# A change to a kernel

A Trainium2 kernel in raw Bass. Each change is traced through the code before it is run; then its result is given, and at the end why.

## The inputs

From the reference program:

~~~python
kernel_name = 'mk_adaln_d1_jaxref_r8_f4a0f6'
~~~

The reference program's inputs, by name, type and shape:

~~~text
L0_attn_x: float32 [2, 1024, 256]
L0_attn_Wq: float32 [256, 2048]
L0_attn_bq: float32 [2048]
L0_attn_Wk: float32 [256, 2048]
L0_attn_bk: float32 [2048]
L0_attn_Wv: float32 [256, 2048]
L0_attn_bv: float32 [2048]
L0_attn_Wo: float32 [2048, 256]
L0_attn_bo: float32 [256]
L0_ffn_wq_gate: int32 [704, 256]
L0_ffn_s_gate: float32 [704]
L0_ffn_wq_up: int32 [704, 256]
L0_ffn_s_up: float32 [704]
L0_ffn_wq_down: int32 [256, 704]
L0_ffn_s_down: float32 [256]
L0_c: float32 [2, 256]
L0_wmod: float32 [256, 1536]
~~~

## The kernel

This version passes the check below. Parts that the changes do not touch are left out, as marked.

~~~python
from contextlib import ExitStack
import numpy as np
import concourse.bass as bass
from concourse import mybir
F32 = mybir.dt.float32
F32R = mybir.dt.float32r
BF16 = mybir.dt.bfloat16
I32 = mybir.dt.int32
ALU = mybir.AluOpType
ACT = mybir.ActivationFunctionType
AX = mybir.AxisListType.X
P = 128
BATCH, SEQ, DIM = 2, 1024, 256
HEADS, DH = 16, 128
INNER = HEADS * DH
HID = 704
TOK = BATCH * SEQ
KT = DIM // P
NQ = SEQ // P
NTT = TOK // P
CH = 512
NCH = TOK // CH
HM = (HID + P - 1) // P
HLAST = HID - (HM - 1) * P
FULL = HM - 1
PAIRS = HEADS // 2
UNITS = 2 * BATCH
# ... lines 28 to 33 left out
COL_BQ, COL_BK, COL_BV = 0, HEADS, 2 * HEADS
COL_C = 3 * HEADS
COL_SG = COL_C + BATCH * KT
COL_SU = COL_SG + HM
COL_SD = COL_SU + HM
NCOLS = COL_SD + KT
SROWS = NCOLS - COL_SG
MOD_SA, MOD_CA, MOD_SB, MOD_CB, MOD_GA, MOD_GB = (KT * j for j in range(6))
LATE_PAIRS = [(which, p) for p in range(HM // 2) for which in range(2)]
DOWN_PAIRS = HM // 2
GU = 8
# ... lines 45 to 57 left out
T_FIRST = [sum(T_GROUPS[:s]) for s in range(NQ)]
T_UNIT = sum(T_GROUPS)
ALL_UNITS = PAIRS * UNITS
WQ, WK, WV, WO = range(4)
TENSOR_PLAN = """make:K0+ make:Q0+ scores:0 turn:6.0- turn:7.0- scores:1 scores:2 turn:7.1- make:P0- turn:0.0
        make:P1- scores:3 turn:1.0 make:W00- make:K1+ scores:4 turn:1.1 make:W01- turn:2.0 make:Q1+
        make:W10- scores:5 turn:3.0 make:W11- turn:3.1 make:V0 turn:4.0 scores:6 make:V1 turn:5.0 scores:7
        turn:5.1"""
SCALAR_PLAN = """out:K0+ exp:7- turn:6.0- exp:0 split:V out:Q0+ turn:7.0- turn:7.1- high:P0- turn:0.0 exp:1 exp:2
        high:P1- high:K0+ high:Q0+ turn:1.0 out:K1+ turn:1.1 split:K exp:3 turn:2.0 exp:4 out:Q1+ turn:3.0
        split:Q exp:5 turn:3.1 turn:4.0 high:V0 high:K1+ high:V1 turn:5.0 exp:6 split:O turn:5.1 high:Q1+"""
VECTOR_PLAN = """max:0 turn:6.0- turn:7.0- turn:7.1- max:1 low:P0- add:K0+ max:2 turn:0.0 add:Q0+ low:P1- max:3
        sum:W00- turn:1.0 max:4 sum:W01- turn:1.1 turn:2.0 sum:W10- max:5 turn:3.0 sum:W11- add:K1+ turn:3.1
        turn:4.0 max:6 low:V0 add:Q1+ low:V1 max:7 turn:5.0 turn:5.1"""
# ... lines 72 to 86 stand in the diff
        make:P1- scores:3 turn:1.0 make:W00- make:K1+ scores:4 turn:1.1 make:W01- turn:2.0 make:Q1+
        make:W10- scores:5 turn:3.0 make:W11- make:L0 turn:3.1 make:L1 turn:4.0 scores:6 make:L2 make:L3 turn:5.0 scores:7
        make:L4 turn:5.1 make:L5""",
    SCALAR_PLAN: """out:K0+ exp:7- turn:6.0- exp:0 out:Q0+ turn:7.0- turn:7.1- float:3 high:P0- turn:0.0 exp:1 exp:2
        high:P1- high:K0+ high:Q0+ turn:1.0 out:K1+ turn:1.1 exp:3 turn:2.0 exp:4 out:Q1+ turn:3.0
        exp:5 turn:3.1 out:L0 turn:4.0 out:L1 high:K1+ out:L2 turn:5.0 out:L3 exp:6 turn:5.1 out:L4 high:Q1+ out:L5""",
    VECTOR_PLAN: """largest:0 max:0 turn:6.0- turn:7.0- turn:7.1- max:1 low:P0- add:K0+ max:2 turn:0.0 add:Q0+ largest:1
        low:P1- max:3 sum:W00- turn:1.0 max:4 sum:W01- turn:1.1 turn:2.0 sum:W10- max:5 turn:3.0 sum:W11- add:K1+ turn:3.1
        turn:4.0 max:6 largest:2 add:Q1+ max:7 turn:5.0 turn:5.1"""}
# ... lines 96 to 105 left out
ENDING = {
# ... lines 107 to 116 left out
def unit_plan(plan, u):
    out = []
    last = {0: PLANS_0, ALL_UNITS - 3: UNIT_29, ALL_UNITS - 2: PLANS_30, ALL_UNITS - 1: PLANS_31, ALL_UNITS: ENDING}
    plan = last.get(u, {}).get(plan, plan)
    for token in plan.split():
        what, name = token.rstrip("+-").split(":")
        v = u + {"+": 1, "-": -1}.get(token[-1], 0)
        if what == "split":
            which = "QKVO".index(name)
# ... lines 126 to 136 stand in the diff
                out.append((what, v, ("qk", v, int(name[0] == "K"), int(name[1]))))
            elif v == ALL_UNITS and what in ("make", "out") and name[1] == "0":
                out.append((what, v, ("gate", "KQ".index(name[0]))))
        elif name[0] == "V":
            piece = ("v", 2 * (v // UNITS) + 1 + v % UNITS // 2, v % 2 * 2 + int(name[1]))
# ... lines 142 to 145 left out
        elif 0 <= v < ALL_UNITS:
            if name[0] == "P":
                out.append((what, v, ("pv", v, int(name[1]))))
            elif name[0] == "W":
                out.append((what, v, ("wo", v, int(name[1]), int(name[2]))))
# ... lines 151 to 153 left out
FIRST_QK = [("qk", 0, 1, 0), ("qk", 0, 0, 0), ("qk", 0, 1, 1), ("qk", 0, 0, 1)]
FIRST_V = [("v", 0, 0), ("v", 0, 1)]
BEFORE_LOOP = FIRST_QK + FIRST_V + [piece for what, _, piece in unit_plan(TENSOR_PLAN, 0) if what == "make"]
PIECES = FIRST_QK + FIRST_V + [piece for u in range(ALL_UNITS + 1) for what, _, piece in unit_plan(TENSOR_PLAN, u)
# ... lines 158 to 164 stand in the diff
        self.i = i
        self.units = range(first, last) if i is None else range(first + UNITS, last + UNITS)
    def work(self, plan):
        return [x for u in self.units for x in unit_plan(plan, u)]
    def count(self, n, per_round):
        return n if self.i is None else self.i * per_round + (n - per_round)
    def pieces(self, piece):
        return self.count(PIECE_AT[piece] + 1, PIECES_PER_PASS)
    def rank(self, piece, more=0):
        return self.count(RANK[piece] + more, PER_PASS[piece[0]])
    def bank(self, piece):
        return PIECE_AT[piece] % 2
# ... lines 177 to 179 left out
    def tiles(self, u, step):
# ... lines 181 to 187 left out
def build(nc, x, wq, bq, wk, bk, wv, bv, wo, bo, wq_gate, s_gate, wq_up, s_up, wq_down, s_down, c, wmod,
          cos, sin, out):
    with ExitStack() as ctx:
        def sem(name):
            return ctx.enter_context(nc.semaphore(name))
        base = (nc.sbuf_base + 31) // 32 * 32
        KB = 1024
        A_HTH, A_HTL, A_Y = 0, 16 * KB, 32 * KB
        A_QK, A_V, A_PT = 48 * KB, 80 * KB, 112 * KB
        A_W, A_ROPE, A_RAW, A_P, A_SMALL = 148 * KB, 172 * KB, 188 * KB, 194 * KB, 194 * KB + 512 * P_BLOCKS
        A_WO, A_O = A_W + 12 * KB, A_W + 16 * KB
        small_at = [A_SMALL]
        def at(name, offset, shape, dt):
            return nc.alloc_sbuf_tensor_at(name, shape, dt, offset=base + offset)
        def small(name, shape, dt):
            size = int(np.prod(shape[1:])) * (2 if dt == BF16 else 4)
            t = at(name, small_at[0], shape, dt)
            small_at[0] += (size + 31) // 32 * 32
            return t
# ... lines 207 to 230 left out
        cols = small("cols", [P, NCOLS], F32)
# ... lines 232 to 237 left out
        bn = small("bn", [P, NTT, 6], F32)
# ... lines 239 to 247 left out
        x_in = at("x_in", A_QK, [P, NTT, DIM], F32)
        wmod_a = at("wmod_a", A_QK + 24 * KB, [P, KT, 4, DIM], F32)
        xn = at("xn", A_PT, [P, NTT, DIM], F32)
        h32 = at("h32", A_PT + 28 * KB, [P, 4, CH], F32)
        wmod_g = at("wmod_g", A_V + 8 * KB, [P, KT, 2, DIM], F32)
        wo_all = at("wo_all", A_Y, [P, HEADS, DIM], F32)
        straight_b = at("straight_b", A_V + 24 * KB, [P, 2, CH], F32)
        swapped_b = at("swapped_b", A_V + 28 * KB, [P, 2, CH], F32)
        b_rows = at("b_rows", A_P, [3 * HEADS, P], F32)
# ... lines 257 to 262 stand in the diff
        int_rest = at("int_rest", A_HTL, [P, 2, HM - 4, DIM], I32)
        f_rest = at("f_rest", A_HTL, [P, 2, HM - 4, DIM], F32)
        int_down = at("int_down", A_RAW, [P, KT, HM * P], I32)
        f_down = at("f_down", A_RAW, [P, KT, HM * P], F32)
        wg_hi = at("wg_hi", A_ROPE, [P, KT, 2 * HID], F32R)
        wg_full = [at("gate_full", A_V, [P, KT, HM * P], F32), at("up_full", A_V + 16 * KB, [P, KT, FULL * P], F32)]
        wd_hi = at("wd_hi", A_W, [P, HM, DIM], F32R)
# ... lines 270 to 281 left out
        xn2 = [at("xn2_0", A_HTL + 4 * KB, [P, 4, DIM], F32), at("xn2_1", A_HTL + 12 * KB, [P, 4, DIM], F32),
               at("xn2_2", A_V + 24 * KB, [P, 4, DIM], F32), at("xn2_3", A_V + 28 * KB, [P, 4, DIM], F32)]
        gu = [at("gu_a", A_ROPE + 11 * KB, [P, 2, CH], F32), at("gu_b", A_PT + 32 * KB, [P, 2, CH], F32)]
        gu_hi = at("gu_hi", A_PT, [P, GU, CH], F32R)
        gu_lo = at("gu_lo", A_PT + 2 * KB * GU, [P, GU, CH], F32R)
        silu_g = at("silu_g", A_P + 4 * KB, [P, 2, CH], F32)
        guess = small("guess", [P, NTT], I32)
        shift_x2 = small("shift_x2", [P, NTT], F32)
        largest = small("largest", [P, 7], F32)
        largest_rest, largest_last = largest[:, 2:4], largest[:, 4:6]
# ... lines 292 to 297 stand in the diff
        ps_r = ctx.enter_context(nc.psum_tensor("ps_r", [P, 2, CH], F32))
        zeroed = sem("zeroed")
        bq_ready = sem("bq_ready")
# ... lines 301 to 304 left out
        s_rows_ready = sem("s_rows_ready")
        x_ready = [sem(f"x_ready{n}") for n in range(NCH)]
        wmod_a_ready = sem("wmod_a_ready")
        wmod_b_ready = sem("wmod_b_ready")
        tables_ready = sem("tables_ready")
        raw_ready = [sem(f"raw_{x}_ready") for x in ("wq", "wk", "wv", "wo")]
        wo_all_ready = sem("wo_all_ready")
        cols_turned = sem("cols_turned")
        cols_ready = sem("cols_ready")
        tanh_ready = sem("tanh_ready")
        silu_ready = sem("silu_ready")
        mod_made = sem("mod_made")
        mod_ready = sem("mod_ready")
        var_ready = sem("var_ready")
        root_ready = sem("root_ready")
        xn_ready = sem("xn_ready")
        xn_turned = sem("xn_turned")
        hhi_ready = sem("hhi_ready")
# ... lines 323 to 328 stand in the diff
        w_hi_ready = [sem(f"{x}_hi_ready") for x in ("wq", "wk", "wv", "wo")]
        w_ready = [sem(f"{x}_ready") for x in ("wq", "wk", "wv", "wo")]
        scores_ready = sem("scores_ready")
# ... lines 332 to 336 left out
        piece_made = sem("piece_made")
        y_added = sem("y_added")
        straight_ready = sem("straight_ready")
# ... lines 340 to 346 left out
        v_ready = sem("v_ready")
# ... lines 348 to 352 left out
        ints_ready = [sem(f"int_{x}_ready") for x in ("gate", "up", "rest", "down")]
# ... lines 354 to 360 left out
        wf_ready = [sem(f"f_{x}_ready") for x in ("gate", "up", "rest", "down")]
# ... lines 362 to 380 left out
        wmod_t = wmod.rearrange("(k p) (j d) -> p k j d", p=P, d=DIM)
# ... lines 382 to 385 left out
        MODS_AT = 2 * SROWS
# ... lines 387 to 411 left out
        def _(sp):
            def load_w(j, n):
                if j == WO:
                    src = wo_t[:, bass.ds(n * 2, 2), :]
                else:
                    src = w_t[j][:, :, bass.ds(n * 2 * DH, 2 * DH)]
                sp.dma_start(w_buffers[j][0], src).then_inc(raw_ready[j], 16)
            def load_x(n):
                sp.dma_start(x_in[:, 4 * n:4 * n + 4, :], x_t[:, 4 * n:4 * n + 4, :]).then_inc(x_ready[n], 16)
            def load_mod(j, part, done):
                sp.dma_start(wmod_a[:, :, j, :], wmod_t[:, :, part, :]).then_inc(done, 16)
            sp.dma_start(c_rows[:, :], c.rearrange("b (k p) -> (b k) p", p=P)).then_inc(c_ready, 16)
            load_x(0)
            load_x(1)
            load_mod(0, 0, wmod_a_ready)
            load_mod(1, 1, wmod_a_ready)
            for n, src in enumerate((bq, bk, bv)):
                sp.dma_start(b_rows[n * HEADS:n * HEADS + HEADS, :], src.rearrange("(h d) -> h d", d=DH))\
                    .then_inc(b_rows_ready, 16)
            load_w(WK, 0)
            load_w(WQ, 0)
            load_x(2)
            load_x(3)
# ... lines 435 to 440 stand in the diff
                sp.wait_ge(straight_ready, ps.rank(piece, 1))
                half = DH // 2
                for a, b in ((0, half), (half, 0)):
                    sp.dma_start(dst[a:a + half, q, :], src[b:b + half, q, :])\
                        .then_inc(first_swapped[RANK[piece]] if piece in FIRST_QK else swapped_ready[q], 16)
            def run(ps):
                for u in ps.units:
                    n = u // UNITS + 1
                    qk = [piece for what, _, piece in unit_plan(TENSOR_PLAN, u) if what == "make" and piece[0] == "qk"]
                    for piece in qk:
                        swap_halves(ps, piece)
                    if n < PAIRS and u % UNITS == 1:
                        for j, shared in ((WK, WK), (WQ, WQ), (WV, WO)):
                            sp.wait_ge(w_ready[shared], ps.passes(n))
                            load_w(j, ps.passes(n))
                    if n < PAIRS and u % UNITS == 2:
                        sp.wait_ge(w_ready[WV], ps.passes(n + 1))
# ... lines 458 to 474 stand in the diff
            sp.wait_ge(w_ready[WV], 1)
            load_w(WO, 0)
            run(Span(0, 1))
            with sp.Fori(0, LAST) as i:
                run(Span(1, 1 + UNITS, i))
            sp.wait_ge(piece_made, PIECE_AT[("qk", ALL_UNITS - 3, 0, 1)] + 1)
            for n, src in enumerate((wq_gate, wq_up)):
                sp.dma_start(int_main[n][:, :, :], src[0:4 * P, :].rearrange("(m p) d -> p m d", p=P))\
                    .then_inc(ints_ready[n], 16)
                sp.dma_start(int_rest[:, n, 0, :], src[4 * P:5 * P, :]).then_inc(ints_ready[2], 16)
                sp.dma_start(int_rest[0:HLAST, n, 1, :], src[5 * P:HID, :]).then_inc(ints_ready[2], 16)
            run(Span(ALL_UNITS - 3, ALL_UNITS - 2))
            for j in range(4):
                sp.wait_ge(w_ready[j], PAIRS)
            down_src = wq_down.rearrange("(k p) h -> p k h", p=P)
            sp.dma_start(int_down[:, :, 0:HID], down_src).then_inc(ints_ready[3], 16)
            sp.dma_start(int_down[:, :, HID:HM * P], down_src[:, :, FULL * P:HID]).then_inc(ints_ready[3], 16)
            run(Span(ALL_UNITS - 2, ALL_UNITS - 1))
            def load_x2(n):
                sp.dma_start(x2[:, 4 * n:4 * n + 4, :], x_t[:, 4 * n:4 * n + 4, :]).then_inc(x2_in_ready[n], 16)
            sp.wait_ge(scores_ready, (ALL_UNITS - 1) * NQ)
            load_x2(0)
            load_x2(1)
            sp.wait_ge(scores_ready, ALL_UNITS * NQ)
            load_x2(2)
            load_x2(3)
            for first, size in OUT_TILES:
                sp.wait_ge(out_ready, first + size)
                sp.dma_start(out_t[:, first:first + size, :], y[:, first:first + size, :]).then_inc(stored, 16)
            sp.wait_ge(stored, 16 * len(OUT_TILES))
# ... lines 505 to 510 stand in the diff
            pool.wait_ge(pool_chain, 2)
            pool.affine_select(out=ident[:, :], in_=ident[:, :], compare_op=ALU.not_equal, fill=1.0, base=0,
                               pattern=[[-1, P]], channel_multiplier=1).then_inc(consts_ready, 1)
# ... lines 514 to 519 left out
            def rotate(ps, piece):
                q, chunk = RANK[piece] % 2, piece[3]
                pool.wait_ge(swapped_ready[q], ps.count((RANK[piece] - 4) // 2 * 32 + 32, PER_PASS["qk"] // 2 * 32))
                cs = slice(chunk * CH, chunk * CH + CH)
                pool.tensor_tensor(swapped[:, q, :], swapped[:, q, :], sin_sb[:, cs], ALU.mult)
                pool.tensor_tensor(straight[:, q, :], straight[:, q, :], cos_sb[:, cs], ALU.mult).then_inc(rotated, 1)
            def qk_low(ps, piece):
                _, unit, which, chunk = piece
                if piece == ("qk", 1, 1, 0):
                    pool.wait_ge(mod_ready, 2)
# ... lines 530 to 537 left out
            for n, piece in enumerate(FIRST_QK):
                buf = rope_buffers(piece)[1][:, n % 2, :]
                pool.wait_ge(first_swapped[n], 32)
                pool.tensor_tensor(buf, buf, sin_sb[:, piece[3] * CH:piece[3] * CH + CH], ALU.mult).then_inc(rotated, 1)
            def run(ps):
                for what, x, piece in ps.work(POOL_PLAN):
# ... lines 544 to 547 left out
                    elif what == "bias":
                        pool.wait_ge(attn_bias_ready, 1)
                        pool.tensor_copy(y[:, 1:NTT, :], y[:, 0, None, :].broadcast_to([P, NTT - 1, DIM])).then_inc(y_added, 1)
# ... lines 551 to 556 left out
            def residual(n, half):
                part = (slice(None), slice(4 * n, 4 * n + 4), slice(None))
# ... lines 559 to 562 left out
                else:
                    pool.wait_ge(pool_chain, 3 + n)
                    pool.tensor_tensor(x2[part], x2[part], y[part], ALU.add).then_inc(x2_ready, 1)
# ... lines 566 to 579 left out
            def h2_low(n):
                pool.wait_ge(h2_hi_ready, n + 1)
                part = (slice(None), n % KT, slice(n // KT * CH, n // KT * CH + CH))
                pool.tensor_tensor(hT_lo[part], h2_at(n), hT_hi[part].bitcast(F32), ALU.subtract).then_inc(h2_ready, 1)
# ... lines 584 to 593 left out
            for n in range(NCH * HM):
# ... lines 595 to 602 left out
                low = gu_lo[:, n % GU, :]
                if size == HLAST:
                    low = gu_hi[HLAST:P, n % GU, :]
# ... lines 606 to 611 left out
        def _(act):
# ... lines 613 to 615 left out
            def qk_out(ps, piece):
                _, unit, which, _ = piece
                q = RANK[piece] % 2
                act.wait_ge(piece_made, ps.pieces(piece))
# ... lines 620 to 623 left out
                bias = (bq_s if which == 0 else cols[:, COL_BK:COL_BK + HEADS])[:, bass.ds(head, 1)]
                nc.scalar.activation(rope_buffers(piece)[0][:, q, :], ps_r[:, ps.bank(piece), :], ACT.Identity, bias=bias,
                                     scale=SCALE if which == 0 else 1.0).then_inc(straight_ready, 1)
            def gate_out(ps, piece):
                act.wait_ge(piece_made, ps.pieces(piece))
# ... lines 629 to 636 left out
            def v_high(ps, piece):
                _, pb, j = piece
                act.wait_ge(piece_made, ps.pieces(piece))
                nc.scalar.activation(v_hi[:, pb % BATCH, 2 * j:2 * j + 2, :],
                                     ps_r[:, ps.bank(piece), :].rearrange("p (t n) -> p t n", t=2),
                                     ACT.Copy).then_inc(v_hi_ready, 1)
            def o_high(ps, piece):
                act.wait_ge(piece_made, ps.pieces(piece))
                nc.scalar.activation(o_hi[:, piece[2], :], ps_r[:, ps.bank(piece), :], ACT.Copy).then_inc(o_hi_ready, 1)
            def col_out(first, size, n, src):
                act.wait_ge(cols_turned, n)
                nc.scalar.activation(cols[:, first:first + size], src[:, 0:size], ACT.Copy).then_inc(cols_ready, 1)
            def mod_out(n, src):
# ... lines 650 to 659 stand in the diff
                if t % 4 == 3:
                    ins.then_inc(xn_ready, 1)
            def roots(n, tiles):
                act.wait_ge(var_ready, n)
                nc.scalar.activation(root[:, tiles], var[:, tiles], ACT.Sqrt).then_inc(root_ready, 1)
            def h_out(n):
# ... lines 666 to 669 left out
                src, shift, gain = ps_t[:, n % 2, :], mod[:, k, b:b + 1], mod[:, KT + k, b:b + 1]
# ... lines 671 to 674 left out
            act.wait_ge(cols_ready, 1)
            nc.scalar.activation(tanh_c[:, :], cols[:, COL_C:COL_SG], ACT.Tanh, scale=0.5).then_inc(tanh_ready, 1)
            roots(1, slice(0, NTT // 2))
            act.wait_ge(mod_made, 1)
# ... lines 679 to 701 left out
            qk_high(first, FIRST_QK[1])
            v_high(first, ("v", 0, 2))
            whiten(12)
# ... lines 705 to 710 stand in the diff
            def turn_out(ps, u, step, j):
                k0, k1 = groups_of(ORDER[step])[j]
                act.wait_ge(turned, ps.groups(u, step, j + 1))
# ... lines 714 to 717 left out
            def exponentials(ps, u, step):
                t = ORDER[step]
                act.wait_ge(max_ready, ps.tiles(u, step + 1))
# ... lines 721 to 735 left out
            def late_out(ps, piece):
                which, first, size = late_span(piece[1])
                act.wait_ge(piece_made, ps.pieces(piece))
                src = ps_r[:, ps.bank(piece), 0:KT * size].rearrange("p (k h) -> p k h", k=KT)
# ... lines 740 to 742 left out
            def down_out(ps, piece):
                n, bank = piece[1], ps.bank(piece)
                act.wait_ge(piece_made, ps.pieces(piece))
                nc.scalar.activation(wd_full[:, 2 * n:2 * n + 2, :],
                                     ps_r[:, bank, :].rearrange("p (m d) -> p m d", m=2), ACT.Copy).then_inc(down_full, 1)
# ... lines 748 to 757 left out
            def h_piece_out(ps, piece):
                act.wait_ge(piece_made, ps.pieces(piece))
# ... lines 760 to 780 left out
            def split_weights(ps, j, n):
# ... lines 782 to 784 left out
                if used in PIECE_AT:
                    act.wait_ge(piece_made, ps.pieces(used))
                w_high(j)
            def do(ps, what, x, piece):
# ... lines 789 to 794 left out
                elif what == "xout":
# ... lines 796 to 799 left out
                    normal(*piece)
                elif what == "silu":
                    gate_silu(*piece)
# ... lines 803 to 810 stand in the diff
                for work in ps.work(SCALAR_PLAN):
                    do(ps, *work)
            run(Span(0, 1))
            with act.Fori(0, LAST) as i:
                run(Span(1, 1 + UNITS, i))
            run(Span(1 + LAST * UNITS, ALL_UNITS + 1))
# ... lines 817 to 826 left out
        def _(dve):
            linked = [0]
            def link(ins):
                linked[0] += 1
                ins.then_inc(dve_chain, 1)
                dve.wait_ge(dve_chain, linked[0])
            norms = [0]
            def norm(src, dst, tiles, tile_ready, done):
                moments(src, tiles, tile_ready)
                reciprocal_roots(tiles)
                normalise(src, dst, tiles, done)
            def moments(src, tiles, tile_ready):
                for t in tiles:
# ... lines 840 to 845 stand in the diff
                link(last)
                part = slice(tiles[0], tiles[-1] + 1)
                nc.vector.tensor_scalar(var[:, part], mv[:, part, 1], EPS, None, ALU.add).then_inc(var_ready, 1)
            def reciprocal_roots(tiles):
                part = slice(tiles[0], tiles[-1] + 1)
                norms[0] += 1
                dve.wait_ge(root_ready, norms[0])
                link(nc.vector.reciprocal(rstd[:, part], root[:, part]))
                link(nc.vector.tensor_tensor(newton[:, part], rstd[:, part], rstd[:, part], ALU.mult))
# ... lines 855 to 865 left out
            nc.vector.tensor_scalar(silu_c[:, :], silu_c[:, :], 0.5, None, ALU.mult).then_inc(silu_ready, 1)
            norm(x_in, lambda t: xn[:, t, :], range(NTT // 2), lambda n: dve.wait_ge(x_ready[n], 16), xn_ready)
            def gains(n):
                part = (slice(None), slice((MOD_CA, MOD_CB)[n], (MOD_CA, MOD_CB)[n] + KT), slice(None))
                dve.wait_ge(mod_ready, n + 1)
                nc.vector.tensor_scalar(mod[part], mod[part], 1.0, None, ALU.add).then_inc(gain_ready, 1)
            gains(0)
            dve.wait_ge(cols_ready, 2)
            nc.vector.tensor_scalar(bq_s[:, :], cols[:, COL_BQ:COL_BQ + HEADS], SCALE, None, ALU.mult).then_inc(bq_ready, 1)
            def h_low(n):
                dve.wait_ge(hhi_ready, n + 1)
# ... lines 877 to 886 stand in the diff
            def qk_add(ps, piece):
                q = RANK[piece] % 2
                here, there = rope_buffers(piece)
                dve.wait_ge(rotated, ps.rank(piece, 1))
                nc.vector.tensor_tensor(here[:, q, :], here[:, q, :], there[:, q, :], ALU.add).then_inc(qk_sum, 1)
            def v_low(ps, piece):
                _, pb, j = piece
                dve.wait_ge(v_hi_ready, ps.rank(piece, 1))
                part = (slice(None), pb % BATCH, slice(2 * j, 2 * j + 2), slice(None))
                nc.vector.tensor_tensor(v_lo[part], ps_r[:, ps.bank(piece), :].rearrange("p (t n) -> p t n", t=2),
                                        v_hi[part].bitcast(F32), ALU.subtract).then_inc(v_ready, 1)
# ... lines 898 to 911 left out
                    .then_inc(qk_ready, 1)
            dve.wait_ge(tables_ready, 32)
            first = Span(0, 0)
# ... lines 915 to 922 stand in the diff
            qk_add(first, FIRST_QK[2])
            first_low(1)
            v_low(first, ("v", 0, 2))
# ... lines 926 to 928 left out
            v_low(first, ("v", 0, 3))
            first_low(3)
            dve.wait_ge(mask_ready, 1)
            def bias_row(ps, piece):
                dve.wait_ge(piece_made, ps.pieces(piece))
# ... lines 934 to 939 stand in the diff
                gates, scaled = mod[:, MOD_GA:MOD_GB + KT, :], mod[:, MOD_GB:MOD_GB + KT, :]
                nc.vector.tensor_scalar(sign[:, :, :], gates, 0.0, 2.0, ALU.is_ge, ALU.mult)
                link(nc.vector.scalar_tensor_tensor(magnitude[:, :, :], gates, -1.0, gates, ALU.mult, ALU.max))
                link(nc.vector.tensor_scalar(magnitude[:, :, :], magnitude[:, :, :], 0.25, None, ALU.max))
                link(nc.vector.scalar_tensor_tensor(gates, sign[:, :, :], -1.0, magnitude[:, :, :], ALU.add, ALU.mult))
                nc.vector.tensor_tensor(scaled, scaled, cols[:, COL_SD:COL_SD + KT, None].broadcast_to([P, KT, BATCH]),
                                        ALU.mult).then_inc(gates_ready, 1)
# ... lines 947 to 954 left out
            def wo_add(ps, piece):
# ... lines 956 to 958 left out
                if j == 0:
                    nc.vector.reciprocal(inv_sum[:, u % 2, 4 * chunk:4 * chunk + 4],
                                         row_sum[:, u % 2, 4 * chunk:4 * chunk + 4]).then_inc(inv_ready, 1)
                    dve.wait_ge(inv_ready, ps.count(RANK[piece] // 2 + 1, PER_PASS["wo"] // 2))
                dve.wait_ge(piece_made, ps.pieces(piece))
                for s in range(2):
                    t = 4 * chunk + 2 * j + s
                    tt = unit_batch(u) * NQ + t
                    ins = nc.vector.scalar_tensor_tensor(
# ... lines 968 to 970 left out
            def x2_moments(n):
                tiles = range(4 * n, 4 * n + 4)
                dve.wait_ge(x2_ready, n + 1)
                for t in tiles:
                    last = nc.vector.bn_stats(bn[:, t, :], x2[:, t, :])
                link(last)
                for t in tiles:
                    last = nc.vector.bn_aggr(mv[:, t, :], bn[:, t, :])
                link(last)
                part = slice(tiles[0], tiles[-1] + 1)
                link(nc.vector.tensor_scalar(var[:, part], mv[:, part, 1], EPS, None, ALU.add))
            def x2_roots(n):
                part = slice(4 * n, 4 * n + 4)
# ... lines 984 to 993 left out
            def row_max(ps, u, step):
                t = ORDER[step]
                dve.wait_ge(scores_ready, ps.tiles(u, step + 1))
# ... lines 997 to 1015 left out
            def weights_width(ps, piece):
                dve.wait_ge(piece_made, ps.pieces(piece))
# ... lines 1018 to 1032 left out
            def do(ps, what, x, piece):
# ... lines 1034 to 1043 left out
                elif what == "width":
                    weights_width(ps, piece)
                elif what == "ffn":
                    gate_times_up(*piece)
                elif what == "xlow":
# ... lines 1049 to 1054 stand in the diff
                for work in ps.work(VECTOR_PLAN):
                    do(ps, *work)
            run(Span(0, 1))
            with dve.Fori(0, LAST) as i:
                run(Span(1, 1 + UNITS, i))
            run(Span(1 + LAST * UNITS, ALL_UNITS + 1))
            def finish(first, size, src):
                part = (slice(None), slice(first, first + size), slice(None))
                link(nc.vector.tensor_tensor(src, src, g_row[1][:, first // NQ, None, :].broadcast_to([P, size, DIM]), ALU.mult))
                ins = nc.vector.tensor_tensor(y[part], src, x2[part], ALU.add)
# ... lines 1065 to 1081 left out
        def _(pe):
# ... lines 1083 to 1093 left out
            def wait_bank(ps, piece):
                old = ps.before(piece)
                if old is None:
                    return
                if old[0] == "qk":
                    pe.wait_ge(straight_ready, ps.rank(old, 1))
                elif old[0] == "v":
                    pe.wait_ge(v_ready, ps.rank(old, 1))
                elif old[0] == "pv":
                    pe.wait_ge(o_ready, ps.rank(old, 1))
                elif old[0] == "gate":
                    pe.wait_ge(g_ready, ps.rank(old, 1))
                elif old[0] == "late":
                    pe.wait_ge(late_full, old[1] + 1)
                elif old[0] == "down":
                    pe.wait_ge(down_full, old[1] + 1)
                elif old[0] == "h":
# ... lines 1111 to 1118 stand in the diff
                    pe.wait_ge(y_added, ps.rank(old, 2))
            def w_at(j, k, first, size):
                return w_hi[:, j, k, first:first + size], w_lo[:, j, k, first:first + size]
            def h_at(k, first, size):
                return hT_hi[:, k, first:first + size], hT_lo[:, k, first:first + size]
            def make(ps, piece):
                wait_bank(ps, piece)
                dst = ps_r[:, ps.bank(piece), :]
                if piece[0] == "qk":
                    _, u, which, chunk = piece
                    if u % UNITS == 0 and chunk == 0:
                        pe.wait_ge(w_ready[which], ps.passes(u // UNITS + 1))
# ... lines 1131 to 1144 left out
                elif piece[0] == "pv":
                    _, u, chunk = piece
                    b, d0 = unit_batch(u), u % 2 * DH
                    if u % 2 == 0 and chunk == 0:
                        pe.wait_ge(v_ready, ps.rank(("v", u // 2, 3), 1))
# ... lines 1150 to 1158 left out
                elif piece[0] == "late":
                    which, first, size = late_span(piece[1])
                    pe.wait_ge(wf_ready[which if first < 4 * P else 2], 1)
                    for k in range(KT):
                        for h0 in range(0, size, P):
                            rows = min(P, size - h0)
                            ins = nc.tensor.transpose(dst[:, k * size + h0:k * size + h0 + rows],
                                                      f_at(which, (first + h0) // P)[0:rows, k * P:k * P + P],
                                                      ident[0:rows, 0:rows])
                elif piece[0] == "down":
                    pe.wait_ge(wf_ready[3], 1)
                    for m in (2 * piece[1], 2 * piece[1] + 1):
# ... lines 1171 to 1186 stand in the diff
                elif piece[0] == "h":
                    k, chunk = piece[1] % KT, piece[1] // KT
                    pe.wait_ge(xn2_ready, 4 * chunk + 4)
                    for t in range(4):
                        ins = nc.tensor.transpose(dst[:, t * P:t * P + P], xn2[chunk][:, t, k * P:k * P + P], ident[:, :])
                elif piece[0] == "gate":
                    pe.wait_ge(gates_ready, 1)
                    for b in range(BATCH):
                        for k in range(KT):
                            column = mod[:, (MOD_GA, MOD_GB)[piece[1]] + k, b:b + 1]
                            ins = nc.tensor.matmul(dst[:, b * DIM + k * P:b * DIM + k * P + P],
                                                   column.broadcast_to([P, P]), ident[:, :], start=True, stop=True)
                else:
                    _, u, chunk, j = piece
                    if j == 0:
                        pe.wait_ge(o_ready, ps.rank(("pv", u, chunk), 1))
                    if u % UNITS == 0 and j == 0 and chunk == 0:
                        pe.wait_ge(w_ready[WO], ps.passes(u // UNITS + 1))
                    for s in range(2):
                        q0 = (2 * j + s) * P
                        ins = three(dst[:, s * DIM:s * DIM + DIM],
                                    (o_hi[:, chunk, q0:q0 + P], o_lo[:, chunk, q0:q0 + P]),
                                    (wo_hi[:, u % 2, :], wo_lo[:, u % 2, :]), True, True)
                ins.then_inc(piece_made, 1)
            def scores(ps, u, step):
                t = ORDER[step]
# ... lines 1213 to 1219 stand in the diff
                    pe.wait_ge(qk_ready, ps.count(4 * u + (2 if t < 4 else 4), PER_PASS["qk"]))
                q = qk_at(u % 2, 0, t * P, P)
                for k0 in range(0, (t + 1) * P, CH):
                    size = min(CH, (t + 1) * P - k0)
                    ins = three(ps_s[:, step % 2, k0:k0 + size], q, qk_at(u % 2, 1, k0, size), True, True)
                ins.then_inc(scores_ready, 1)
            def turn(ps, u, step, j):
                t = ORDER[step]
                k0, k1 = groups_of(t)[j]
                if j == 0:
                    pe.wait_ge(exp_ready, ps.tiles(u, step + 1))
                bank = (T_FIRST[step] + j) % 2
# ... lines 1232 to 1241 left out
            def turn_rows(src, size, dst):
                nc.tensor.transpose(dst, src[:, :], ident[0:size, 0:size]).then_inc(cols_turned, 1)
            def modulation(n, dst):
                for j in ((0, 1), (2, 3, 4, 5))[n]:
                    for k in range(KT):
                        for kk in range(KT):
                            at_ = (KT * (j - 2 * n) + k) * BATCH
                            src = wmod_a[:, kk, j, k * P:k * P + P] if j < 4 else wmod_g[:, kk, j - 4, k * P:k * P + P]
                            ins = nc.tensor.matmul(dst[:, at_:at_ + BATCH], src,
                                                   silu_c[:, kk:BATCH * KT:KT], start=kk == 0, stop=kk == KT - 1)
                return ins
# ... lines 1253 to 1256 left out
            modulation(0, ps_s[:, 1, :]).then_inc(mod_made, 1)
# ... lines 1258 to 1266 left out
            def turn_xn(n):
                if n >= 2:
                    pe.wait_ge(hhi_ready, n - 1)
                turn_tokens(lambda t: xn[:, t, :], n % 2, xn_ready, n, xn_turned)
# ... lines 1271 to 1273 left out
            for n, piece in enumerate(FIRST_QK):
                pe.wait_ge(hT_ready, KT * (n // 2) + KT)
                make(Span(0, 0), piece)
# ... lines 1277 to 1285 stand in the diff
                    turn_xn(*piece)
                else:
                    make(ps, piece)
            def run(ps):
                for work in ps.work(TENSOR_PLAN):
# ... lines 1291 to 1298 stand in the diff
            def turn_xn2(n):
                k, chunk = n % KT, n // KT
                if n - 2 >= GROUPS4 // 2:
# ... lines 1302 to 1306 left out
            def down(n, j, wide_weights):
# ... lines 1308 to 1357 left out
            def chunks(wide_weights):
# ... lines 1359 to 1373 left out
                pe.wait_ge(out_ready, NTT - 4)
# ... lines 1375 to 1411 left out
~~~

## The check

Each version is built for the chip and then run in the instruction-level simulator with its race detector on. The run must end, and the outputs must be finite and agree with the reference within bounds. A version can fail by a data race, a semaphore race, a deadlock, NaN or inf, wrong values, a read of memory that it has not written, or a refusal by the build. The simulator fills memory that was never written with NaN and refuses most reads of bytes that still belong to an earlier tile.

## Change 1, to the kernel above

~~~diff
--- before.py
+++ after.py
@@ -72,15 +72,15 @@
 POOL_PLAN = """rotate:K0+ split:V rotate:Q0+ low:K0+ low:Q0+ rotate:K1+ split:K rotate:Q1+ split:Q low:K1+ low:Q1+
         split:O"""
 PLANS_0 = {
-    TENSOR_PLAN: """make:P0- make:P1- scores:0 xn:4 make:K0+ xn:5 scores:1 make:Q0+ xn:6 xn:7 make:M scores:2 turn:0.0
-        scores:3 turn:1.0 make:K1+ turn:1.1 scores:4 turn:2.0 make:B scores:5 make:Q1+ turn:3.0 turn:3.1 make:V0
-        turn:4.0 scores:6 make:V1 turn:5.0 scores:7 turn:5.1""",
-    SCALAR_PLAN: """exp:0 out:K0+ xout:4 xout:5 exp:1 out:Q0+ xout:6 xout:7 out:M exp:2 turn:0.0
+    TENSOR_PLAN: """make:P0- make:P1- mods:1 scores:0 xn:4 make:K0+ xn:5 scores:1 make:Q0+ xn:6 xn:7 scores:2 turn:0.0
+        scores:3 turn:1.0 make:K1+ turn:1.1 scores:4 turn:2.0 scores:5 make:Q1+ turn:3.0 turn:3.1 make:V0
+        turn:4.0 scores:6 make:V1 turn:5.0 scores:7 turn:5.1 make:B""",
+    SCALAR_PLAN: """exp:0 out:K0+ xout:4 xout:5 exp:1 out:Q0+ xout:6 xout:7 exp:2 turn:0.0
         high:K0+ turn:1.0 exp:3 high:Q0+ turn:1.1 out:K1+ turn:2.0 exp:4 out:Q1+ turn:3.0
         exp:5 turn:3.1 turn:4.0 high:V0 high:K1+ high:V1 turn:5.0 exp:6 split:O turn:5.1 high:Q1+""",
-    VECTOR_PLAN: """max:0 xlow:4 xlow:5 max:1 xlow:6 xlow:7 add:K0+ max:2 turn:0.0 add:Q0+ max:3
-        turn:1.0 turn:1.1 gates:0 max:4 turn:2.0 sum:B max:5 turn:3.0 add:K1+ turn:3.1
-        turn:4.0 max:6 low:V0 add:Q1+ low:V1 max:7 turn:5.0 turn:5.1""",
+    VECTOR_PLAN: """max:0 max:1 xlow:4 xlow:5 bias:0 add:K0+ xlow:6 xlow:7 max:2 turn:0.0 add:Q0+ max:3
+        turn:1.0 bias:1 turn:1.1 max:4 turn:2.0 bias:2 max:5 turn:3.0 add:K1+ turn:3.1
+        turn:4.0 max:6 low:V0 low:V1 add:Q1+ max:7 turn:5.0 bias:3 turn:5.1 gates:0 sum:B""",
     POOL_PLAN: """rotate:K0+ rotate:Q0+ low:K0+ low:Q0+ rotate:K1+ rotate:Q1+ low:K1+ low:Q1+ bias:0 split:O"""}
 PLANS_30 = {
     TENSOR_PLAN: """make:K0+ make:Q0+ scores:0 turn:6.0- turn:7.0- scores:1 scores:2 turn:7.1- make:P0- turn:0.0
@@ -126,11 +126,11 @@
             n = v // UNITS + (which != WO)
             if v % UNITS == (0 if which == WO else 2) and n < PAIRS and v < ALL_UNITS:
                 out.append((what, which, n))
-        elif name[0] in "LDHXMB":
-            kind = {"L": "late", "D": "down", "H": "h", "X": "width", "M": "mods", "B": "bias"}[name[0]]
+        elif name[0] in "LDHXB":
+            kind = {"L": "late", "D": "down", "H": "h", "X": "width", "B": "bias"}[name[0]]
             out.append((what, v, (kind, int(name[1:] or 0))))
         elif what in ("float", "largest", "moments", "newton", "normal", "ffn", "silu", "gu", "xn", "xout", "xlow",
-                      "gates", "bias"):
+                      "gates", "bias", "mods"):
             out.append((what, v, (int(name),)))
         elif name[0] in "KQ":
             if 1 <= v < ALL_UNITS:
@@ -158,7 +158,7 @@
                                if what == "make"]
 PIECE_AT = {piece: n for n, piece in enumerate(PIECES)}
 RANK = {piece: sum(other[0] == piece[0] for other in PIECES[:n]) for piece, n in PIECE_AT.items()}
-PER_PASS = {"qk": 4 * UNITS, "v": 2 * UNITS, "pv": 2 * UNITS, "wo": 4 * UNITS, "gate": 0, "mods": 0, "bias": 0, "late": 0, "down": 0, "h": 0, "width": 0}
+PER_PASS = {"qk": 4 * UNITS, "v": 2 * UNITS, "pv": 2 * UNITS, "wo": 4 * UNITS, "gate": 0, "bias": 0, "late": 0, "down": 0, "h": 0, "width": 0}
 PIECES_PER_PASS = sum(PER_PASS.values())
 class Span:
     def __init__(self, first, last, i=None):
@@ -257,6 +257,7 @@
         c_rows = at("c_rows", A_P + 512, [BATCH * KT, P], F32)
         s_rows = at("s_rows", A_O + 1024, [SROWS, P], F32)
         bo_wide = at("bo_wide", A_O, [P, DIM], F32)
+        bias_parts = at("bias_parts", A_O + 2 * KB, [P, DIM], F32)
         x2 = at("x2", A_QK, [P, NTT, DIM], F32)
         int_main = [at("int_gate", A_HTH, [P, 4, DIM], I32), at("int_up", A_HTH + 8 * KB, [P, 4, DIM], I32)]
         f_main = [at("f_gate", A_HTH, [P, 4, DIM], F32), at("f_up", A_HTH + 8 * KB, [P, 4, DIM], F32)]
@@ -292,6 +293,7 @@
         largest_of = small("largest_of", [P, 1], F32)
         largest_all = small("largest_all", [1, 1], F32)
         wide = small("wide", [1, 1], I32)
+        ones = small("ones", [P, 1], F32)
         assert base + small_at[0] <= nc.sbuf_usable_end, (base + small_at[0], nc.sbuf_usable_end)
         ps_s = ctx.enter_context(nc.psum_tensor("ps_s", [P, 2, SEQ], F32))
         ps_t = ctx.enter_context(nc.psum_tensor("ps_t", [P, 2, CH], F32))
@@ -323,6 +325,7 @@
         hT_ready = sem("hT_ready")
         shift_ready = sem("shift_ready")
         attn_bias_ready = sem("attn_bias_ready")
+        bias_parts_ready = sem("bias_parts_ready")
         pool_chain = sem("pool_chain")
         dve_chain = sem("dve_chain")
         gain_ready = sem("gain_ready")
@@ -435,6 +438,17 @@
             sp.dma_start(cos_sb[:, :], cos).then_inc(tables_ready, 16)
             sp.dma_start(sin_sb[:, :], sin).then_inc(tables_ready, 16)
             load_w(WV, 0)
+            load_mod(2, 3, wmod_b_ready)
+            load_mod(3, 4, wmod_b_ready)
+            for j, part in enumerate((2, 5)):
+                sp.dma_start(wmod_g[:, :, j, :], wmod_t[:, :, part, :]).then_inc(wmod_b_ready, 16)
+            sp.wait_ge(zeroed, 2)
+            for src, r0 in ((s_gate, 0), (s_up, HM)):
+                sp.dma_start(s_rows[r0:r0 + HM - 1, :], src[0:(HM - 1) * P].rearrange("(m p) -> m p", p=P))\
+                    .then_inc(s_rows_ready, 16)
+                sp.dma_start(s_rows[r0 + HM - 1:r0 + HM, 0:HLAST],
+                             src[(HM - 1) * P:HID].rearrange("(a p) -> a p", a=1)).then_inc(s_rows_ready, 16)
+            sp.dma_start(s_rows[2 * HM:SROWS, :], s_down.rearrange("(k p) -> k p", p=P)).then_inc(s_rows_ready, 16)
             def swap_halves(ps, piece):
                 q = RANK[piece] % 2
                 src, dst = rope_buffers(piece)
@@ -458,17 +472,6 @@
                         load_w(WO, ps.passes(n))
             for piece in FIRST_QK:
                 swap_halves(Span(0, 0), piece)
-            load_mod(2, 3, wmod_b_ready)
-            load_mod(3, 4, wmod_b_ready)
-            for j, part in enumerate((2, 5)):
-                sp.dma_start(wmod_g[:, :, j, :], wmod_t[:, :, part, :]).then_inc(wmod_b_ready, 16)
-            sp.wait_ge(zeroed, 1)
-            for src, r0 in ((s_gate, 0), (s_up, HM)):
-                sp.dma_start(s_rows[r0:r0 + HM - 1, :], src[0:(HM - 1) * P].rearrange("(m p) -> m p", p=P))\
-                    .then_inc(s_rows_ready, 16)
-                sp.dma_start(s_rows[r0 + HM - 1:r0 + HM, 0:HLAST],
-                             src[(HM - 1) * P:HID].rearrange("(a p) -> a p", a=1)).then_inc(s_rows_ready, 16)
-            sp.dma_start(s_rows[2 * HM:SROWS, :], s_down.rearrange("(k p) -> k p", p=P)).then_inc(s_rows_ready, 16)
             sp.dma_start(bo_wide[:, :], bo.rearrange("(a n) -> a n", a=1).broadcast_to([P, DIM]))\
                 .then_inc(wo_all_ready, 16)
             sp.dma_start(wo_all[:, :, :], wo_t).then_inc(wo_all_ready, 16)
@@ -505,6 +508,7 @@
         @block.gpsimd
         def _(pool):
             pool.memset(s_rows[:, :], 0.0).then_inc(zeroed, 1)
+            pool.memset(ones[:, :], 1.0).then_inc(zeroed, 1)
             pool.memset(largest[:, :], 0.0).then_inc(largest_cleared, 1)
             pool.memset(ident[:, :], 0.0).then_inc(pool_chain, 1)
             pool.memset(mask_wide[:, :], 0.0).then_inc(pool_chain, 1)
@@ -650,10 +654,10 @@
                 first, last = ((MOD_SA, MOD_SB), (MOD_SB, MOD_GB + KT))[n]
                 nc.scalar.activation(mod[:, first:last, :], src[:, 0:(last - first) * BATCH].rearrange("p (j b) -> p j b", b=BATCH),
                                      ACT.Copy).then_inc(mod_ready, 1)
-            def mods_out(ps, piece):
-                act.wait_ge(piece_made, ps.pieces(piece))
-                col_out(COL_SG, SROWS, 3, ps_r[:, ps.bank(piece), 0:SROWS])
-                mod_out(1, ps_r[:, ps.bank(piece), MODS_AT:CH])
+            def late_mods_out():
+                act.wait_ge(mod_made, 2)
+                col_out(COL_SG, SROWS, 3, ps_s[:, 1, CH:2 * CH])
+                mod_out(1, ps_s[:, 1, CH + MODS_AT:2 * CH])
             def whiten(t):
                 act.wait_ge(shift_ready, 1)
                 ins = nc.scalar.activation(xn[:, t, :], x_in[:, t, :], ACT.Identity, bias=shift_x2[:, t:t + 1], scale=rstd[:, t:t + 1])
@@ -705,6 +709,7 @@
             whiten(13)
             qk_high(first, FIRST_QK[2])
             v_high(first, ("v", 0, 3))
+            late_mods_out()
             whiten(14)
             whiten(15)
             qk_high(first, FIRST_QK[3])
@@ -803,8 +808,7 @@
                 elif what == "gu":
                     gu_high(*piece)
                 elif what == "out":
-                    {"qk": qk_out, "gate": gate_out, "late": late_out, "down": down_out, "h": h_piece_out,
-                     "mods": mods_out}[piece[0]](ps, piece)
+                    {"qk": qk_out, "gate": gate_out, "late": late_out, "down": down_out, "h": h_piece_out}[piece[0]](ps, piece)
                 else:
                     {"qk": qk_high, "v": v_high, "pv": o_high}[piece[0]](ps, piece)
             def run(ps):
@@ -840,6 +844,8 @@
                     if t % 4 == 0:
                         tile_ready(t // 4)
                     last = nc.vector.bn_stats(bn[:, t, :], src[:, t, :])
+                spreads(last, tiles)
+            def spreads(last, tiles):
                 link(last)
                 for t in tiles:
                     last = nc.vector.bn_aggr(mv[:, t, :], bn[:, t, :])
@@ -877,10 +883,14 @@
                 part = (slice(None), n % KT, slice(n // KT * CH, n // KT * CH + CH))
                 nc.vector.tensor_tensor(hT_lo[part], h32[:, n % 4, :], hT_hi[part].bitcast(F32), ALU.subtract)\
                     .then_inc(hT_ready, 1)
+            late = slice(NTT // 2, NTT)
             for n in range(GROUPS4 // 2):
+                if n in (0, 2):
+                    dve.wait_ge(x_ready[2 + n // 2], 16)
+                    for t in range(NTT // 2 + 2 * n, NTT // 2 + 2 * n + 4):
+                        last = nc.vector.bn_stats(bn[:, t, :], x_in[:, t, :])
                 h_low(n)
-            late = slice(NTT // 2, NTT)
-            moments(x_in, range(NTT // 2, NTT), lambda n: dve.wait_ge(x_ready[n], 16))
+            spreads(last, range(NTT // 2, NTT))
             reciprocal_roots(range(NTT // 2, NTT))
             nc.vector.scalar_tensor_tensor(shift_x2[:, late], mv[:, late, 0], -1.0, rstd[:, late], ALU.mult, ALU.mult)\
                 .then_inc(shift_ready, 1)
@@ -915,8 +925,8 @@
             cosine(0)
             v_low(first, FIRST_V[0])
             qk_add(first, FIRST_QK[0])
+            v_low(first, FIRST_V[1])
             cosine(1)
-            v_low(first, FIRST_V[1])
             qk_add(first, FIRST_QK[1])
             first_low(0)
             cosine(2)
@@ -934,6 +944,21 @@
                 dve.wait_ge(wo_all_ready, 32)
                 nc.vector.tensor_tensor(y[:, 0, :], ps_r[:, ps.bank(piece), 0:DIM], bo_wide[:, :], ALU.add)\
                     .then_inc(attn_bias_ready, 1)
+            def bias_part(n):
+                if n == 0:
+                    dve.wait_ge(wo_all_ready, 32)
+                    dve.wait_ge(cols_ready, 2)
+                for h in range(4 * n, 4 * n + 4):
+                    column = cols[:, COL_BV + h:COL_BV + h + 1]
+                    if h == 0:
+                        ins = nc.vector.tensor_scalar(bias_parts[:, :], wo_all[:, h, :], column, None, ALU.mult)
+                    else:
+                        ins = nc.vector.scalar_tensor_tensor(bias_parts[:, :], wo_all[:, h, :], column, bias_parts[:, :],
+                                                             ALU.mult, ALU.add)
+                    if h < HEADS - 1:
+                        link(ins)
+                    else:
+                        ins.then_inc(bias_parts_ready, 1)
             def gate_columns():
                 gains(1)
                 dve.wait_ge(cols_ready, 3)
@@ -1049,6 +1074,8 @@
                     h_low(*piece)
                 elif what == "gates":
                     gate_columns()
+                elif what == "bias":
+                    bias_part(*piece)
                 else:
                     {"qk": qk_add, "v": v_low, "pv": o_low, "wo": wo_add, "bias": bias_row}[piece[0]](ps, piece)
             def run(ps):
@@ -1111,8 +1138,6 @@
                     pe.wait_ge(h2_hi_ready, old[1] + 1)
                 elif old[0] == "width":
                     pe.wait_ge(wide_ready, 1)
-                elif old[0] == "mods":
-                    pe.wait_ge(mod_ready, 2)
                 elif old[0] == "bias":
                     pe.wait_ge(attn_bias_ready, 1)
                 else:
@@ -1171,16 +1196,10 @@
                         for k in range(KT):
                             at_ = m % 2 * DIM + k * P
                             ins = nc.tensor.transpose(dst[:, at_:at_ + P], f_down[:, k, m * P:m * P + P], ident[:, :])
-                elif piece[0] == "mods":
-                    pe.wait_ge(s_rows_ready, 80)
-                    turn_rows(s_rows, SROWS, dst[:, 0:SROWS])
-                    pe.wait_ge(wmod_b_ready, 64)
-                    ins = modulation(1, dst[:, MODS_AT:CH])
                 elif piece[0] == "bias":
-                    pe.wait_ge(wo_all_ready, 32)
-                    for h in range(HEADS):
-                        ins = nc.tensor.matmul(dst[:, 0:DIM], cols[:, COL_BV + h:COL_BV + h + 1].broadcast_to([P, P]),
-                                               wo_all[:, h, :], start=h == 0, stop=h == HEADS - 1)
+                    pe.wait_ge(zeroed, 2)
+                    pe.wait_ge(bias_parts_ready, 1)
+                    ins = nc.tensor.matmul(dst[:, 0:DIM], ones[:, :].broadcast_to([P, P]), bias_parts[:, :], start=True, stop=True)
                 elif piece[0] == "width":
                     pe.wait_ge(largest_ready, 1)
                     ins = nc.tensor.transpose(dst[0:1, 0:P], largest_of[:, :], ident[:, :])
@@ -1213,7 +1232,7 @@
                 if u * NQ + step == 0:
                     pe.wait_ge(cols_ready, 2)
                 elif u * NQ + step == 1:
-                    pe.wait_ge(mod_ready, 1)
+                    pe.wait_ge(mod_ready, 2)
                 else:
                     pe.wait_ge(exp_ready, ps.tiles(u, step - 1))
                 if step < 2:
@@ -1277,9 +1296,17 @@
             pe.wait_ge(w_ready[WV], 1)
             for piece in FIRST_V:
                 make(Span(0, 0), piece)
+            def late_mods():
+                pe.wait_ge(mod_ready, 1)
+                pe.wait_ge(s_rows_ready, 80)
+                turn_rows(s_rows, SROWS, ps_s[:, 1, CH:CH + SROWS])
+                pe.wait_ge(wmod_b_ready, 64)
+                modulation(1, ps_s[:, 1, CH + MODS_AT:2 * CH]).then_inc(mod_made, 1)
             def do(ps, what, x, piece):
                 if what == "scores":
                     scores(ps, x, *piece)
+                elif what == "mods":
+                    late_mods()
                 elif what == "turn":
                     turn(ps, x, *piece)
                 elif what == "xn":
@@ -1291,8 +1318,6 @@
                     do(ps, *work)
             run(Span(0, 1))
             pe.wait_ge(hT_ready, GROUPS4)
-            pe.wait_ge(v_ready, sum(piece[0] == "v" for piece in BEFORE_LOOP))
-            pe.wait_ge(straight_ready, sum(piece[0] == "qk" for piece in BEFORE_LOOP))
             with pe.Fori(0, LAST) as i:
                 run(Span(1, 1 + UNITS, i))
             run(Span(1 + LAST * UNITS, ALL_UNITS))
~~~

### Trace

**Step 1. The diff, hunk by hunk.**
- `PLANS_0`: `make:M`/`out:M` go; `mods:1` precedes `scores:0`; `make:B` is PE's last token of unit 0, and `gates:0 sum:B` are DVE's last; `bias:0..3` join DVE.
- `unit_plan`: kind M goes; `mods` becomes a plain verb.
- `PER_PASS`: the zero `mods` entry goes.
- Buffers: `bias_parts` at `A_O + 2 * KB`, 1 KiB; `ones` `[P,1]`; semaphore `bias_parts_ready`.
- SP: `wmod_b`, `wmod_g` and `s_rows` loads move before the swaps; `zeroed` wait becomes 2.
- Pool: memset of `ones` increments `zeroed`.
- ACT: `late_mods_out` reads `ps_s[:, 1, CH:]`, waiting for `mod_made` 2.
- DVE: late `bn_stats` interleaved with `h_low`; `FIRST_V[1]` moved up; `bias_part` added.
- PE: `late_mods`; bias is one matmul of `ones`; `scores:1` waits for `mod_ready` 2; the `old[0] == "mods"` case and two pre-loop waits (`v_ready`, `straight_ready`) go.

**Step 2. Token parsing.** `mods:1` has name "1", misses `"LDHXB"`, and yields `(1,)`; PE's `do` calls `late_mods()`. DVE's `bias:n` yields `(n,)` and reaches `bias_part`, while `sum:B` has verb `sum` and reaches `bias_row`. Pool already handles its own `bias:0`. All names resolve.

**Step 3. Modulation in `ps_s`.** `ps_s` has 8 KiB per partition, four banks; `ps_s[:, 1, CH:]` is the fourth. PE waits for `mod_ready` 1, `s_rows_ready` 80 (five DMAs of 16) and `wmod_b_ready` 64 (four DMAs). Each DMA count is the full total, so no partial increment meets it. The first modulation used the start of `ps_s[:, 1, :]`, another bank. ACT reads after `mod_made` 2 and `cols_turned` 3. Could `scores:1` overwrite the bank early? `pe.wait_ge(mod_ready, 2)` follows both ACT copies, since `mod_out(1)` is the later one in ACT's FIFO. That closes it.

**Step 4. Does ACT's new wait deadlock?** `late_mods_out` follows `v_high` of `("v", 0, 3)`. PE reaches `mods:1` before needing whitened tiles 14 and 15, and the loads it awaits now precede `swap_halves` on SP. No cycle shows. `zeroed` reaches 2 by two Pool memsets.

**Step 5. Statistics.** At n=0, tiles 8 to 11 follow `x_ready[2]`; at n=2, tiles 12 to 15 follow `x_ready[3]`. `spreads(last, ...)` links the last `bn_stats`; VectorE is strict FIFO. All eight tiles are covered before `bn_aggr`.

**Step 6. Bias parts.** `bias_part(0)` waits for `wo_all_ready` 32 and `cols_ready` 2. Head 0 writes, heads 1 to 14 are each linked before the next read, and head 15 increments `bias_parts_ready`. PE waits for that and for `zeroed` 2 (`ones` written). The sum over partitions of the products equals the former sum over heads. `bias_parts` spans A_O+2048 to A_O+3072; `bo_wide` ends at +1024, and `s_rows` has 14 rows of 512 bytes per partition, ending at +1536. No overlap.

**Step 7. `bo_wide` against `o_hi` in unit 1.** `bo_wide` is read later now, by `sum:B`. ACT's `high:P0-` in unit 1 comes after `exp:0`, which awaits unit 1's `max:0`, and DVE issues that after `sum:B`. This access is ordered.

**Step 8. Ring banks around the loop.** `bank` is `PIECE_AT % 2`. Removing M changes the parity of everything after it, but a pass has 16+8+8+16 = 48 pieces, even, so parity holds across iterations. The printed unit 0 makes end: K0, Q0, K1, Q1, V0, V1, B. Unit 1 begins `make:K0+ make:Q0+`. Call B's index n. K0+ is n+1, in V1's bank; Q0+ is n+2, in B's bank.

**Step 9. What does PE wait for before those two?** `ps.before` is in left-out lines; the callers' use implies two places back. Inside `Fori`, the Span's units are 5 to 8, with counts lowered by one round. Unit 5's K0+ has unit 4's V0 as predecessor, and its Q0+ has unit 4's V1, since the regular plan ends in `make:V0 ... make:V1`. At i=0 this means `v_ready` for unit 0's V0 and V1. Thus the loop's waits describe a tail of V0, V1, while the real tail is V0, V1, B.

**Step 10. K0+ in V1's bank.** The wait covers V0 only, and the removed `pe.wait_ge(v_ready, ...)` used to cover V1. But `make:B` waited for `bias_parts_ready`, incremented in `bias:3`, which stands after `low:V1` in DVE's strict FIFO. K0+ is therefore still ordered after V1's reads; ACT's read preceded DVE's.

**Step 11. Q0+ in B's bank.** B's reader is `nc.vector.tensor_tensor(y[:, 0, :], ps_r[:, ps.bank(piece), 0:DIM], bo_wide...)`, which increments `attn_bias_ready`. PE's only printed wait on it is `elif old[0] == "bias"`. That needs B as the static predecessor, which only unit 1's own Q0+ has, but the loop body is built from units 5 to 8. So this case never runs for Q0+. At i=0, Q0+ waits for V1 and writes the bank with no order against `sum:B`.

**Step 12. Could another wait order it?** Between `make:B` and this Q0+ stand `hT_ready` (met by `h_low`, earlier than `sum:B`), K0+ with its `v_ready` wait, and Q0+. The `w_ready` wait applies only at u % 4 == 0, and here the piece's unit is 2. `scores:0` comes after Q0+. Lines 1131 to 1144 are left out and cannot be checked. Meanwhile DVE, after releasing B through `bias:3`, still has `turn:5.1` and the chain of `gates:0` before `sum:B`, so K0+'s matmuls can finish first. The Trainium skill's PSUM page says that a TensorE write and a VectorE access to one bank and quadrant must be kept apart by a semaphore, since the hardware does not arbitrate. In the old order B sat mid-unit, and a later unit 0 piece waited for `attn_bias_ready`.

**Step 13. Weighing.** The modulation move, interleaved statistics and bias arithmetic close. The one open place is Q0+ of unit 1 writing the ring bank that `sum:B` still has to read. On the printed lines nothing orders them, so the race detector should report a PSUM race there. Wrong bias values could follow, but the race is met first.

Verdict before the run: it fails with a data race (chance of passing: 12 in 100).

### Result

The version failed with a data race.

~~~text
PsumBankConflict: PSUM bank conflict (core 0): DVE READ(ps_r) and the earlier PE WRITE(ps_r) both use PSUM bank 6, partitions 0-31, and nothing orders them: the earlier instruction is PE instruction #255 and engine DVE is only synchronized with PE instructions through #243.
Prior Instruction I-3628 :  PE Matmult out=[dt.float32@ps_r_set:[[1024, 128], [1, 512]]] in=[dt.float32r@hT_hi_49_set+3072:[[4096, 128], [1, 512]], dt.float32r@w_lo_59_set+256:[[1536, 128], [1, 128]]] start_tensor_calc=False stop_tensor_calc=True tile_size=(128, 128) tile_position=(0, 0)  update:S[piece_made]++1
Current Instruction I-2176 : DVE TensorTensor wait:S[wo_all_ready]>=32 out=[dt.float32@y_51_set:[[4096, 128], [1, 256]]] in=[dt.float32@ps_r_set:[[1024, 128], [1, 256]], dt.float32@bo_wide_100_set:[[256, 128], [1, 256]]] op=AluOpType.add  update:S[attn_bias_ready]++1
~~~

## Trying a fix

Step 11 found it: PE #255, in bank 6 (`ps_r` bank 0), closes Q0+, while DVE reads B, knowing PE only through #243. The loop's static predecessor omits B. Before `pe.Fori`, PE must wait for `attn_bias_ready`, once, where the removed pre-loop waits stood.

~~~diff
--- before.py
+++ after.py
@@ -1319,4 +1319,5 @@
             run(Span(0, 1))
             pe.wait_ge(hT_ready, GROUPS4)
+            pe.wait_ge(attn_bias_ready, 1)
             with pe.Fori(0, LAST) as i:
                 run(Span(1, 1 + UNITS, i))
~~~

`sum:B` increments `attn_bias_ready` after its read, so both ring banks are free before the loop: V1's `v_low` precedes it in DVE's queue. No printed DVE work before `sum:B` needs PE's loop, so no deadlock shows, and the count is 1. `bo_wide` is also read before PE makes the P0 piece that overwrites it. A second fault in the moved loads or in left-out lines remains the main risk. Chance of passing: 85 in 100.

The patched version passed the check.

The run confirms that one PE wait on `attn_bias_ready` before `pe.Fori` orders the ring and that no deadlock follows; the patched version was not run on a chip. The patch cures the fault. It gives up PE starting K0+ while DVE finishes unit 0, though only Q0+ needed the wait. "the P0 piece that overwrites it" is wrong: PE writes PSUM; the later ACT copy into `o_hi` is meant, whose placement was a guess at left-out lines.

## Why change 1 failed

The deciding rule is the one step 12 takes from the Trainium skill's PSUM page: two engines on one bank and quadrant need a semaphore between them. Before the change, V0 followed B in its bank inside unit 0 and took the `attn_bias_ready` wait, and unit 0 ended in V0, V1, as the loop's waits assume. A chip would be harmed: the hardware does not arbitrate, and Q0+ can overwrite B's sum before it is read (not run).

The trace in hindsight. Step 11 decided it, resting on the bank parity in step 8 and the units 5 to 8 substitution in step 9; these hold. Step 8's remark that removing M changes the parity of everything after it is true of that removal alone. B moves as well, so Q1, V0, V1 and B keep their old parity, while K1 and the pieces from unit 1 on change theirs.

The first result shows that nothing in the left-out lines 1131 to 1144 orders the pair, the doubt left in step 12. It is consistent with the two-places-back reading of `ps.before` in step 9, which was inferred from left-out lines, but does not prove it. Step 7 rests partly on the left-out bodies of `exponentials` and `row_max`. The patched version passed, so the check found no second fault. That also bears on step 10: K0+ was not reported before the patch, and the added wait now covers V1's reads too.

To carry over. When the order of the pieces changes in a peeled unit before a loop whose waits are derived from a later round, compare the real last pieces in each ring bank with the predecessors that the loop's waits assume. Where they differ, another chain of waits must order the reuse, as it does for K0+ in step 10, or a wait must be added, as for Q0+.
